# A change to a kernel

A Trainium2 kernel in Tile for eight cores. Each change is traced through the code before it is run; then its result is given, and at the end why.

## The inputs

From the reference program:

~~~python
kernel_name = 'mk_adaln_ffn_d1_seqx_r2_4e7306'
~~~

The reference program's inputs, by name, type and shape, before any split over the cores:

~~~text
x: bfloat16 [16, 512, 1024]
cond_1024: bfloat16 [16, 512]
L0_cond_W3: bfloat16 [512, 1024]
L0_cond_b3: bfloat16 [1024]
L0_cond_W2: bfloat16 [1024, 1024]
L0_cond_b2: bfloat16 [1024]
L0_ffn_W_base: bfloat16 [1024, 1024]
L0_ffn_b_base: bfloat16 [1024]
L0_ffn_A_s: bfloat16 [1024, 16]
L0_ffn_B_s: bfloat16 [16, 1024]
L0_ffn_A_r: bfloat16 [6, 1024, 16]
L0_ffn_B_r: bfloat16 [6, 16, 1024]
L0_ffn_W_router: bfloat16 [1024, 6]
L0_ffn_b_router: bfloat16 [6]
~~~

## The kernel

This version passes the check below.

~~~python
import concourse.bass as bass
from concourse import mybir
from concourse.libnrt import ArmIdentity, get_dma_mask_from_physical
from concourse.masks import make_identity
BF = mybir.dt.bfloat16
F32 = mybir.dt.float32
U32 = mybir.dt.uint32
ACT = mybir.ActivationFunctionType
ALU = mybir.AluOpType
AX = ("core_a", "core_b", "hbm")
N_ARMS = 128
EXPERTS, RANK, TOPK = 6, 16, 2
RALL = EXPERTS * RANK + RANK
HCOLS = RALL + 8
def input_shard_spec():
    return {"x": (AX, None, None), "cond_1024": (AX, None)}
def kernel(tc, ins, outs):
    nc = tc.nc
    out = outs[0]
    x = ins["x"]
    by_logical = {a.logical: a for a in (ArmIdentity(k, n=N_ARMS) for k in range(N_ARMS))}
    with (
        tc.sbuf_pool(name="const", bufs=1) as const,
        tc.sbuf_pool(name="big", bufs=4) as big,
        tc.sbuf_pool(name="work", bufs=2) as work,
        tc.psum_pool(name="acc", bufs=5) as accp,
        tc.psum_pool(name="tp", bufs=2) as tpp,
        tc.psum_pool(name="hp", bufs=1) as hpp,
    ):
        x_sb = [const.tile([128, 4, 4, 256], BF, name=f"x{b}") for b in range(2)]
        w2 = const.tile([128, 4, 2, 2, 512], BF, name="w2")
        wb = const.tile([128, 2, 4, 1024], BF, name="wb")
        a_sb = const.tile([128, 2, 4, HCOLS], BF, name="a_sb")
        b_sb = const.tile([RALL + 1, 1024], BF, name="b_sb")
        recv = const.tile([128, 8 * 7 * 1024], BF, name="recv")
        a_raw = const.tile([128, 2, EXPERTS + 1, 4 * RANK], BF, name="a_raw")
        r_raw = const.tile([128, 2, 4 * EXPERTS], BF, name="r_raw")
        identf = const.tile([128, 128], F32, name="identf")
        identb = const.tile([128, 128], BF, name="identb")
        condt = const.tile([128, 2, 4], BF, name="condt")
        b3t = const.tile([128, 4, 2], BF, name="b3t")
        b2b = const.tile([128, 2, 4], BF, name="b2b")
        b2t = const.tile([128, 2, 4], F32, name="b2t")
        brb = const.tile([128, 8], BF, name="brb")
        brt = const.tile([128, 8], F32, name="brt")
        iota = const.tile([128, 8], F32, name="iota")
        warm = const.tile([128, 512], BF, name="warm")
        qa = const.tile([128, 4, 2, 2], F32, name="qa")
        q512 = const.tile([128, 4, 2, 2], F32, name="q512")
        w3 = big.tile([128, 4, 4, 256], BF, name="w3", tag="big")
        xsrc = x.rearrange("b (t p) d -> b p t d", p=128)
        w2src = ins["L0_cond_W2"].rearrange("(j p r) f -> j p r f", p=128, r=2)
        w3src = ins["L0_cond_W3"].rearrange("(p k) d -> p k d", p=128)
        wbsrc = ins["L0_ffn_W_base"].rearrange("(h p m) n -> h p m n", p=128, m=4)
        arsrc = ins["L0_ffn_A_r"].rearrange("e (h p m) r -> h p e (m r)", p=128, m=4)
        assrc = ins["L0_ffn_A_s"].rearrange("(h p m) r -> p h (m r)", p=128, m=4)
        wrsrc = ins["L0_ffn_W_router"].rearrange("(h p m) e -> p h (m e)", p=128, m=4)
        def load_x(eng, b, j):
            eng.dma_start(x_sb[b][:, j], xsrc[b][:, :, 256 * j : 256 * j + 256])
        def load_w2(eng, j, h):
            eng.dma_start(w2[:, j, h], w2src[j][:, :, 512 * h : 512 * h + 512])
        def load_w3(eng, j):
            eng.dma_start(w3[:, j], w3src[:, :, 256 * j : 256 * j + 256])
        nc.scalar.dma_start(condt[:], ins["cond_1024"].rearrange("b (p k) -> p b k", p=128))
        nc.vector.memset(warm[:], 0.0)
        make_identity(nc, identf[:])
        nc.gpsimd.dma_start(b3t[:], ins["L0_cond_b3"].rearrange("(j p r) -> p j r", p=128, r=2))
        for j in range(4):
            load_x(nc.sync, 0, j)
            load_w3(nc.scalar if j < 2 else nc.sync, j)
            load_w2(nc.sync, j, 0)
        for j in range(4):
            load_w2(nc.sync, j, 1)
        nc.gpsimd.dma_start(b2b[:], ins["L0_cond_b2"].rearrange("(h p m) -> p h m", p=128, m=4))
        nc.vector.tensor_copy(identb[:], identf[:])
        nc.gpsimd.iota(iota[:], [[1, 8]], base=0, channel_multiplier=0, allow_small_or_imprecise_dtypes=True)
        nc.gpsimd.dma_start(
            brb[:, 0:EXPERTS], ins["L0_ffn_b_router"].rearrange("(o e) -> o e", o=1).to_broadcast([128, EXPERTS])
        )
        for h in range(2):
            nc.sync.dma_start(a_raw[:, h, 0:EXPERTS, :], arsrc[h])
        nc.sync.dma_start(a_raw[:, :, EXPERTS, :], assrc)
        nc.sync.dma_start(r_raw[:], wrsrc)
        nc.sync.dma_start(wb[:, 0], wbsrc[0])
        nc.sync.dma_start(wb[:, 1], wbsrc[1])
        nc.sync.dma_start(b_sb[0 : EXPERTS * RANK, :], ins["L0_ffn_B_r"].rearrange("e r n -> (e r) n"))
        nc.sync.dma_start(b_sb[EXPERTS * RANK : RALL, :], ins["L0_ffn_B_s"][:, :])
        nc.sync.dma_start(b_sb[RALL : RALL + 1, :], ins["L0_ffn_b_base"].rearrange("(o n) -> o n", o=1))
        for j in range(4):
            load_x(nc.sync, 1, j)
        nc.gpsimd.memset(a_sb[:, :, :, RALL + EXPERTS :], 0.0)
        for h in range(2):
            nc.gpsimd.tensor_copy(
                a_sb[:, h, :, 0:RALL].rearrange("p m (e r) -> p m e r", r=RANK),
                a_raw[:, h].rearrange("p e (m r) -> p m e r", r=RANK),
            )
        nc.gpsimd.tensor_copy(
            a_sb[:, :, :, RALL : RALL + EXPERTS], r_raw[:].rearrange("p h (m e) -> p h m e", e=EXPERTS)
        )
        nc.vector.tensor_copy(b2t[:], b2b[:])
        nc.vector.memset(brt[:], -3.0e38)
        nc.vector.tensor_copy(brt[:, 0:EXPERTS], brb[:, 0:EXPERTS])
        def q_embed(j):
            psq = hpp.tile([128, 2, 2], F32, name="psq", tag="ph")
            for r in range(2):
                for k in range(4):
                    nc.tensor.matmul(
                        psq[:, r, :], lhsT=w3[:, j, k, r : r + 255 : 2], rhs=condt[:, :, k], start=k == 0, stop=k == 3
                    )
            nc.vector.tensor_tensor(
                qa[:, j], psq[:], b3t[:, j].unsqueeze(2).to_broadcast([128, 2, 2]), ALU.add
            )
            nc.vector.tensor_scalar(qa[:, j], qa[:, j], 0.0, None, ALU.max)
            nc.vector.tensor_scalar(q512[:, j], qa[:, j], 512.0, None, ALU.mult)
        def transpose_x(b, j, xs):
            pst = tpp.tile([128, 512], F32, name="pst", tag="tp")
            for t in range(4):
                nc.tensor.transpose(
                    pst[:, 128 * t : 128 * t + 128], x_sb[b][:, j, t].bitcast(F32), identf[:]
                )
            view = pst[:].bitcast(BF).rearrange("p (n r) -> p r n", r=2)
            raw = work.tile([128, 2, 512], BF, name="raw", tag="raw")
            vs = work.tile([128, 2], F32, name="vs", tag="vs")
            for r in range(2):
                nc.scalar.activation(raw[:, r, :], view[:, r, :], ACT.Copy, accum_out=vs[:, r : r + 1])
            vq = work.tile([128, 2], F32, name="vq", tag="vq")
            nc.vector.tensor_tensor(vq[:], vs[:], qa[:, j, :, b], ALU.mult)
            for r in range(2):
                nc.vector.tensor_scalar(
                    xs[:, j, r, :], raw[:, r, :], q512[:, j, r, b : b + 1], vq[:, r : r + 1], ALU.mult, ALU.add
                )
        def s1_step(ps, xs, h, j, cols):
            n = cols.stop - cols.start
            for r in range(2):
                for m in range(4):
                    dst = ps[m * n // 512][:, m * n % 512 : m * n % 512 + n]
                    nc.tensor.matmul(
                        dst, lhsT=w2[:, j, h, r, m:512:4], rhs=xs[:, j, r, cols],
                        start=(j == 0 and r == 0 and m * n % 512 == 0),
                        stop=(j == 3 and r == 1 and (m + 1) * n % 512 == 0),
                    )
        def s1_evict(ps, yt, h, cols):
            n = cols.stop - cols.start
            for m in range(4):
                src = ps[m * n // 512][:, m * n % 512 : m * n % 512 + n]
                nc.scalar.activation(yt[:, h, m, cols], src, ACT.Relu, bias=b2t[:, h, m : m + 1])
        def s1_banks(n):
            return [accp.tile([128, 512], F32, name="s1", tag="acc") for _ in range(4 * n // 512)]
        def stage1_quarter(xs, yt, t):
            cols = slice(128 * t, 128 * t + 128)
            for h in range(2):
                ps = s1_banks(128)
                for j in range(4):
                    s1_step(ps, xs, h, j, cols)
                s1_evict(ps, yt, h, cols)
        def route(ph):
            lg = work.tile([128, 8], F32, name="lg", tag="lg")
            nc.vector.tensor_tensor(lg[:], ph[:, RALL : RALL + 8], brt[:], ALU.add)
            mx = work.tile([128, 8], F32, name="mx", tag="mx")
            nc.vector.max(mx[:], lg[:])
            nmx = work.tile([128, 1], F32, name="nmx", tag="nmx")
            nc.vector.tensor_scalar(nmx[:], mx[:, 0:1], -1.0, None, ALU.mult)
            ex = work.tile([128, 8], F32, name="ex", tag="ex")
            sm = work.tile([128, 1], F32, name="sm", tag="sm")
            nc.scalar.activation(ex[:], lg[:], ACT.Exp, bias=nmx[:], accum_out=sm[:])
            ix = work.tile([128, 8], U32, name="ix", tag="ix")
            nc.vector.max_index(ix[:], mx[:], lg[:])
            ixf = work.tile([128, 8], F32, name="ixf", tag="ixf")
            nc.vector.tensor_copy(ixf[:], ix[:])
            k0 = work.tile([128, 8], F32, name="k0", tag="k0")
            nc.vector.tensor_scalar(k0[:], iota[:], ixf[:, 0:1], None, ALU.is_equal)
            k1 = work.tile([128, 8], F32, name="k1", tag="k1")
            nc.vector.scalar_tensor_tensor(k1[:], iota[:], ixf[:, 1:2], k0[:], ALU.is_equal, ALU.add)
            rs = work.tile([128, 1], F32, name="rs", tag="rs")
            nc.vector.reciprocal(rs[:], sm[:])
            wt = work.tile([128, 8], F32, name="wt", tag="wt")
            nc.vector.scalar_tensor_tensor(wt[:], ex[:], rs[:], k1[:], ALU.mult, ALU.mult)
            hw = work.tile([128, RALL + 1], BF, name="hw", tag="hw")
            nc.vector.memset(hw[:, RALL : RALL + 1], 1.0)
            nc.vector.tensor_tensor(
                hw[:, 0 : EXPERTS * RANK].rearrange("p (e r) -> p e r", r=RANK),
                ph[:, 0 : EXPERTS * RANK].rearrange("p (e r) -> p e r", r=RANK),
                wt[:, 0:EXPERTS].unsqueeze(2).to_broadcast([128, EXPERTS, RANK]),
                ALU.mult,
            )
            nc.vector.tensor_copy(hw[:, EXPERTS * RANK : RALL], ph[:, EXPERTS * RANK : RALL])
            return hw
        def stage2(b, t, yt, last=False):
            tok = slice(128 * t, 128 * t + 128)
            ph = hpp.tile([128, HCOLS], F32, name="ph", tag="ph")
            for k in range(8):
                nc.tensor.matmul(
                    ph[:], lhsT=yt[:, k // 4, k % 4, tok], rhs=a_sb[:, k // 4, k % 4, :], start=k == 0, stop=k == 7
                )
            hw = route(ph)
            po = [accp.tile([128, 512], F32, name=f"po{n}", tag="acc") for n in range(2)]
            def main(n, ks):
                for k in ks:
                    nc.tensor.matmul(
                        po[n][:], lhsT=yt[:, k // 4, k % 4, tok], rhs=wb[:, k // 4, k % 4, 512 * n : 512 * n + 512],
                        start=k == 0, stop=False,
                    )
            def tail(n):
                nc.tensor.matmul(po[n][:], lhsT=hwt[:], rhs=b_sb[:, 512 * n : 512 * n + 512], start=False, stop=True)
                nc.vector.tensor_tensor(
                    ot[b][:, t, 512 * n : 512 * n + 512].rearrange("p (j d) -> p j d", d=256),
                    po[n][:].rearrange("p (j d) -> p j d", d=256),
                    x_sb[b][:, 2 * n : 2 * n + 2, t],
                    ALU.add,
                )
            main(0, range(8))
            main(1, range(3))
            pt = tpp.tile([RALL + 1, 128], BF, name="pt", tag="tp")
            nc.tensor.transpose(pt[:], hw[:], identb[:])
            hwt = work.tile([RALL + 1, 128], BF, name="hwt", tag="hwt")
            nc.scalar.copy(hwt[:], pt[:])
            if last:
                main(1, range(3, 5))
                tail(0)
                main(1, range(5, 8))
            else:
                main(1, range(3, 8))
                tail(0)
            tail(1)
        xs = [big.tile([128, 4, 2, 512], BF, name=f"xs{b}", tag="big") for b in range(2)]
        yt = [big.tile([128, 2, 4, 512], BF, name=f"yt{b}", tag="big") for b in range(2)]
        ot = [big.tile([128, 4, 1024], BF, name=f"ot{b}", tag="big") for b in range(2)]
        full = slice(0, 512)
        with tc.manual_schedule(engines={mybir.EngineType.PE}):
            wps = accp.tile([128, 512], F32, name="wps", tag="acc")
            for _ in range(10):
                nc.tensor.matmul(wps[:], lhsT=warm[:, 0:128], rhs=warm[:], start=True, stop=True)
            ps = s1_banks(512)
            q_embed(0)
            transpose_x(0, 0, xs[0])
            for j in range(4):
                if j < 3:
                    q_embed(j + 1)
                    transpose_x(0, j + 1, xs[0])
                s1_step(ps, xs[0], 0, j, full)
            s1_evict(ps, yt[0], 0, full)
            ps = s1_banks(512)
            for j in range(4):
                s1_step(ps, xs[0], 1, j, full)
            s1_evict(ps, yt[0], 1, full)
            stage2(0, 0, yt[0])
            for j in range(4):
                transpose_x(1, j, xs[1])
            stage2(0, 1, yt[0])
            stage1_quarter(xs[1], yt[1], 0)
            stage2(0, 2, yt[0])
            stage1_quarter(xs[1], yt[1], 1)
            stage2(0, 3, yt[0])
            stage2(1, 0, yt[1])
            stage1_quarter(xs[1], yt[1], 2)
            stage2(1, 1, yt[1])
            stage1_quarter(xs[1], yt[1], 3)
            stage2(1, 2, yt[1])
            stage2(1, 3, yt[1], last=True)
        oview = out.rearrange("(r b) (t p) d -> b t p r d", b=2, p=128)
        pieces = [(c, 0, 1024) for c in range(7)] + [(7, 0, 512), (7, 512, 512)]
        with tc.collective(replica_groups=[list(range(8))], shared_outs=[recv[:]], sems=len(pieces)) as cc:
            for arm in tc.SwitchCoreId([mybir.EngineType.Pool, mybir.EngineType.SP], n=N_ARMS):
                rank = arm.logical % 8
                base = arm.logical - rank
                dst = by_logical[base].pa
                if rank:
                    mask = get_dma_mask_from_physical(arm.pa.phys, dst.phys)
                    for sem, (c, c0, n) in zip(cc.sems, pieces):
                        at = 7 * 1024 * c + 7 * c0 + (rank - 1) * n
                        cc.remote_dma(
                            recv[:, at : at + n], ot[c // 4][:, c % 4, c0 : c0 + n], remote_sem=sem,
                            pid=dst.pnc, routing_id=dst.rid, dma_engine_mask=mask,
                        )
                else:
                    cc.wait_entry_barrier(synchronizes=[recv[:]])
                    inc = sum(
                        get_dma_mask_from_physical(by_logical[base + r].pa.phys, dst.phys).bit_count()
                        for r in range(1, 8)
                    )
                    landed = []
                    for sem, (c, c0, n) in zip(cc.sems, pieces):
                        at = 7 * 1024 * c + 7 * c0
                        landed.append(recv[:, at : at + 7 * n])
                        cc.wait_inc(sem, inc, acquire=[landed[-1]])
                    for got, (c, c0, n) in zip(landed, pieces):
                        to = oview[c // 4, c % 4][:, :, c0 : c0 + n]
                        nc.sync.dma_start(to[:, 0, :], ot[c // 4][:, c % 4, c0 : c0 + n])
                        nc.sync.dma_start(to[:, 1:8, :], got.rearrange("p (r n) -> p r n", n=n))
~~~

## The check

Each version is built for the chip and then run in the instruction-level simulator with its race detector on. The run must end, and the outputs must be finite and agree with the reference within bounds. A version can fail by a data race, a semaphore race, a deadlock, NaN or inf, wrong values, a read of memory that it has not written, or a refusal by the build. The simulator fills memory that was never written with NaN and refuses most reads of bytes that still belong to an earlier tile. Tile gives a tile its slot at its first write; tiles of one tag take their slots in the order in which the code first writes them, while other ready work may be reordered; a deadlock over slots is found when the kernel is built.

## Change 1, to the kernel above

~~~diff
--- before.py
+++ after.py
@@ -67,7 +67,7 @@
         nc.gpsimd.dma_start(b3t[:], ins["L0_cond_b3"].rearrange("(j p r) -> p j r", p=128, r=2))
         for j in range(4):
             load_x(nc.sync, 0, j)
-            load_w3(nc.scalar if j < 2 else nc.sync, j)
+            load_w3(nc.sync, j)
             load_w2(nc.sync, j, 0)
         for j in range(4):
             load_w2(nc.sync, j, 1)
@@ -112,22 +112,22 @@
             )
             nc.vector.tensor_scalar(qa[:, j], qa[:, j], 0.0, None, ALU.max)
             nc.vector.tensor_scalar(q512[:, j], qa[:, j], 512.0, None, ALU.mult)
-        def transpose_x(b, j, xs):
+        def transpose_x(b, j):
             pst = tpp.tile([128, 512], F32, name="pst", tag="tp")
             for t in range(4):
-                nc.tensor.transpose(
-                    pst[:, 128 * t : 128 * t + 128], x_sb[b][:, j, t].bitcast(F32), identf[:]
-                )
+                nc.tensor.transpose(pst[:, 128 * t : 128 * t + 128], x_sb[b][:, j, t].bitcast(F32), identf[:])
             view = pst[:].bitcast(BF).rearrange("p (n r) -> p r n", r=2)
-            raw = work.tile([128, 2, 512], BF, name="raw", tag="raw")
-            vs = work.tile([128, 2], F32, name="vs", tag="vs")
-            for r in range(2):
-                nc.scalar.activation(raw[:, r, :], view[:, r, :], ACT.Copy, accum_out=vs[:, r : r + 1])
-            vq = work.tile([128, 2], F32, name="vq", tag="vq")
-            nc.vector.tensor_tensor(vq[:], vs[:], qa[:, j, :, b], ALU.mult)
-            for r in range(2):
+            raw = [work.tile([128, 512], BF, name=f"raw{r}", tag=f"raw{r}") for r in range(2)]
+            vs = [work.tile([128, 1], F32, name=f"vs{r}", tag=f"vs{r}") for r in range(2)]
+            nc.scalar.activation(raw[0][:], view[:, 0, :], ACT.Copy, accum_out=vs[0][:])
+            nc.vector.tensor_scalar(raw[1][:], view[:, 1, :], 1.0, None, ALU.mult, ALU.add, accum_out=vs[1][:])
+            return raw, vs
+        def scale_x(b, j, raw, vs):
+            for r in (1, 0):
+                vq = work.tile([128, 1], F32, name=f"vq{r}", tag=f"vq{r}")
+                nc.vector.tensor_tensor(vq[:], vs[r][:], qa[:, j, r, b : b + 1], ALU.mult)
                 nc.vector.tensor_scalar(
-                    xs[:, j, r, :], raw[:, r, :], q512[:, j, r, b : b + 1], vq[:, r : r + 1], ALU.mult, ALU.add
+                    xs[b][:, j, r, :], raw[r][:], q512[:, j, r, b : b + 1], vq[:], ALU.mult, ALU.add
                 )
         def s1_step(ps, xs, h, j, cols):
             n = cols.stop - cols.start
@@ -143,16 +143,18 @@
             n = cols.stop - cols.start
             for m in range(4):
                 src = ps[m * n // 512][:, m * n % 512 : m * n % 512 + n]
-                nc.scalar.activation(yt[:, h, m, cols], src, ACT.Relu, bias=b2t[:, h, m : m + 1])
+                if m % 2:
+                    nc.vector.tensor_scalar(yt[:, h, m, cols], src, b2t[:, h, m : m + 1], 0.0, ALU.add, ALU.max)
+                else:
+                    nc.scalar.activation(yt[:, h, m, cols], src, ACT.Relu, bias=b2t[:, h, m : m + 1])
         def s1_banks(n):
             return [accp.tile([128, 512], F32, name="s1", tag="acc") for _ in range(4 * n // 512)]
-        def stage1_quarter(xs, yt, t):
+        def stage1_quarter(t, h):
             cols = slice(128 * t, 128 * t + 128)
-            for h in range(2):
-                ps = s1_banks(128)
-                for j in range(4):
-                    s1_step(ps, xs, h, j, cols)
-                s1_evict(ps, yt, h, cols)
+            ps = s1_banks(128)
+            for j in range(4):
+                s1_step(ps, xs[1], h, j, cols)
+            s1_evict(ps, yt[1], h, cols)
         def route(ph):
             lg = work.tile([128, 8], F32, name="lg", tag="lg")
             nc.vector.tensor_tensor(lg[:], ph[:, RALL : RALL + 8], brt[:], ALU.add)
@@ -185,80 +187,147 @@
             )
             nc.vector.tensor_copy(hw[:, EXPERTS * RANK : RALL], ph[:, EXPERTS * RANK : RALL])
             return hw
-        def stage2(b, t, yt, last=False):
-            tok = slice(128 * t, 128 * t + 128)
-            ph = hpp.tile([128, HCOLS], F32, name="ph", tag="ph")
-            for k in range(8):
-                nc.tensor.matmul(
-                    ph[:], lhsT=yt[:, k // 4, k % 4, tok], rhs=a_sb[:, k // 4, k % 4, :], start=k == 0, stop=k == 7
-                )
-            hw = route(ph)
-            po = [accp.tile([128, 512], F32, name=f"po{n}", tag="acc") for n in range(2)]
-            def main(n, ks):
+        class Chunk:
+            def __init__(self, c, segs=((0, 512), (512, 512))):
+                self.b, self.t, self.segs = c // 4, c % 4, segs
+                self.tok = slice(128 * self.t, 128 * self.t + 128)
+                self.ph, self.po = None, {}
+            def lhs(self, k):
+                return yt[self.b][:, k // 4, k % 4, self.tok]
+            def low(self, ks=range(8)):
+                if self.ph is None:
+                    self.ph = hpp.tile([128, HCOLS], F32, name="ph", tag="ph")
                 for k in ks:
                     nc.tensor.matmul(
-                        po[n][:], lhsT=yt[:, k // 4, k % 4, tok], rhs=wb[:, k // 4, k % 4, 512 * n : 512 * n + 512],
+                        self.ph[:], lhsT=self.lhs(k), rhs=a_sb[:, k // 4, k % 4, :], start=k == 0, stop=k == 7
+                    )
+                if ks[-1] == 7:
+                    self.hw = route(self.ph)
+            def main(self, i, ks=range(8)):
+                c0, n = self.segs[i]
+                if i not in self.po:
+                    self.po[i] = accp.tile([128, 512], F32, name="po", tag="acc")
+                for k in ks:
+                    nc.tensor.matmul(
+                        self.po[i][:, 0:n], lhsT=self.lhs(k), rhs=wb[:, k // 4, k % 4, c0 : c0 + n],
                         start=k == 0, stop=False,
                     )
-            def tail(n):
-                nc.tensor.matmul(po[n][:], lhsT=hwt[:], rhs=b_sb[:, 512 * n : 512 * n + 512], start=False, stop=True)
+            def turn(self):
+                pt = tpp.tile([RALL + 1, 128], BF, name="pt", tag="tp")
+                nc.tensor.transpose(pt[:], self.hw[:], identb[:])
+                self.hwt = work.tile([RALL + 1, 128], BF, name="hwt", tag="hwt")
+                nc.scalar.copy(self.hwt[:], pt[:])
+            def tail(self, i):
+                c0, n = self.segs[i]
+                po = self.po[i][:, 0:n]
+                nc.tensor.matmul(po, lhsT=self.hwt[:], rhs=b_sb[:, c0 : c0 + n], start=False, stop=True)
                 nc.vector.tensor_tensor(
-                    ot[b][:, t, 512 * n : 512 * n + 512].rearrange("p (j d) -> p j d", d=256),
-                    po[n][:].rearrange("p (j d) -> p j d", d=256),
-                    x_sb[b][:, 2 * n : 2 * n + 2, t],
+                    ot[self.b][:, self.t, c0 : c0 + n].rearrange("p (j d) -> p j d", d=256),
+                    po.rearrange("p (j d) -> p j d", d=256),
+                    x_sb[self.b][:, c0 // 256 : (c0 + n) // 256, self.t],
                     ALU.add,
                 )
-            main(0, range(8))
-            main(1, range(3))
-            pt = tpp.tile([RALL + 1, 128], BF, name="pt", tag="tp")
-            nc.tensor.transpose(pt[:], hw[:], identb[:])
-            hwt = work.tile([RALL + 1, 128], BF, name="hwt", tag="hwt")
-            nc.scalar.copy(hwt[:], pt[:])
-            if last:
-                main(1, range(3, 5))
-                tail(0)
-                main(1, range(5, 8))
-            else:
-                main(1, range(3, 8))
-                tail(0)
-            tail(1)
-        xs = [big.tile([128, 4, 2, 512], BF, name=f"xs{b}", tag="big") for b in range(2)]
-        yt = [big.tile([128, 2, 4, 512], BF, name=f"yt{b}", tag="big") for b in range(2)]
-        ot = [big.tile([128, 4, 1024], BF, name=f"ot{b}", tag="big") for b in range(2)]
+        xs, yt, ot = [], [], []
+        for b in range(2):
+            xs.append(big.tile([128, 4, 2, 512], BF, name=f"xs{b}", tag="big"))
+            yt.append(big.tile([128, 2, 4, 512], BF, name=f"yt{b}", tag="big"))
+        for b in range(2):
+            ot.append(big.tile([128, 4, 1024], BF, name=f"ot{b}", tag="big"))
         full = slice(0, 512)
+        lo, hi = range(4), range(4, 8)
+        third = ((0, 512), (512, 256), (768, 256))
+        c = [Chunk(i, third if i > 5 else ((0, 512), (512, 512))) for i in range(8)]
         with tc.manual_schedule(engines={mybir.EngineType.PE}):
             wps = accp.tile([128, 512], F32, name="wps", tag="acc")
-            for _ in range(10):
+            for _ in range(6):
                 nc.tensor.matmul(wps[:], lhsT=warm[:, 0:128], rhs=warm[:], start=True, stop=True)
             ps = s1_banks(512)
-            q_embed(0)
-            transpose_x(0, 0, xs[0])
+            def prepare(j):
+                got = transpose_x(0, j)
+                q_embed(j)
+                scale_x(0, j, *got)
+            prepare(0)
             for j in range(4):
                 if j < 3:
-                    q_embed(j + 1)
-                    transpose_x(0, j + 1, xs[0])
+                    prepare(j + 1)
                 s1_step(ps, xs[0], 0, j, full)
             s1_evict(ps, yt[0], 0, full)
             ps = s1_banks(512)
             for j in range(4):
                 s1_step(ps, xs[0], 1, j, full)
             s1_evict(ps, yt[0], 1, full)
-            stage2(0, 0, yt[0])
-            for j in range(4):
-                transpose_x(1, j, xs[1])
-            stage2(0, 1, yt[0])
-            stage1_quarter(xs[1], yt[1], 0)
-            stage2(0, 2, yt[0])
-            stage1_quarter(xs[1], yt[1], 1)
-            stage2(0, 3, yt[0])
-            stage2(1, 0, yt[1])
-            stage1_quarter(xs[1], yt[1], 2)
-            stage2(1, 1, yt[1])
-            stage1_quarter(xs[1], yt[1], 3)
-            stage2(1, 2, yt[1])
-            stage2(1, 3, yt[1], last=True)
+            c[0].low(lo)
+            c[0].main(0, lo)
+            c[0].main(1, lo)
+            c[0].low(hi)
+            c[0].main(0, hi)
+            scale_x(1, 0, *transpose_x(1, 0))
+            c[0].main(1, hi)
+            scale_x(1, 1, *transpose_x(1, 1))
+            c[0].turn()
+            c[1].low()
+            c[0].tail(0)
+            c[0].tail(1)
+            c[1].main(0)
+            c[1].main(1, lo)
+            scale_x(1, 2, *transpose_x(1, 2))
+            c[1].turn()
+            c[2].low()
+            c[1].main(1, hi)
+            c[1].tail(0)
+            c[1].tail(1)
+            scale_x(1, 3, *transpose_x(1, 3))
+            c[2].main(0)
+            c[2].main(1, lo)
+            c[2].turn()
+            c[3].low()
+            c[2].main(1, hi)
+            c[2].tail(0)
+            c[2].tail(1)
+            c[3].main(0)
+            c[3].turn()
+            c[3].main(1)
+            c[3].tail(0)
+            c[3].tail(1)
+            stage1_quarter(0, 0)
+            stage1_quarter(0, 1)
+            stage1_quarter(1, 0)
+            c[4].low()
+            stage1_quarter(1, 1)
+            c[4].turn()
+            c[4].main(0)
+            c[4].tail(0)
+            c[5].low()
+            c[4].main(1)
+            c[4].tail(1)
+            c[5].turn()
+            stage1_quarter(2, 0)
+            c[5].main(0)
+            c[5].tail(0)
+            stage1_quarter(2, 1)
+            c[5].main(1)
+            c[5].tail(1)
+            c[6].low()
+            stage1_quarter(3, 0)
+            c[6].turn()
+            c[6].main(0)
+            c[6].tail(0)
+            c[6].main(1)
+            c[6].tail(1)
+            stage1_quarter(3, 1)
+            c[6].main(2)
+            c[6].tail(2)
+            c[7].low()
+            c[7].main(0)
+            c[7].main(1)
+            c[7].turn()
+            c[7].main(2, lo)
+            c[7].tail(0)
+            c[7].tail(1)
+            c[7].main(2, hi)
+            c[7].tail(2)
         oview = out.rearrange("(r b) (t p) d -> b t p r d", b=2, p=128)
-        pieces = [(c, 0, 1024) for c in range(7)] + [(7, 0, 512), (7, 512, 512)]
+        pieces = [(i, 0, 1024) for i in range(5)] + [(i, *seg) for i in (5, 6, 7) for seg in c[i].segs]
         with tc.collective(replica_groups=[list(range(8))], shared_outs=[recv[:]], sems=len(pieces)) as cc:
             for arm in tc.SwitchCoreId([mybir.EngineType.Pool, mybir.EngineType.SP], n=N_ARMS):
                 rank = arm.logical % 8
@@ -266,10 +335,10 @@
                 dst = by_logical[base].pa
                 if rank:
                     mask = get_dma_mask_from_physical(arm.pa.phys, dst.phys)
-                    for sem, (c, c0, n) in zip(cc.sems, pieces):
-                        at = 7 * 1024 * c + 7 * c0 + (rank - 1) * n
+                    for sem, (i, c0, n) in zip(cc.sems, pieces):
+                        at = 7 * 1024 * i + 7 * c0 + (rank - 1) * n
                         cc.remote_dma(
-                            recv[:, at : at + n], ot[c // 4][:, c % 4, c0 : c0 + n], remote_sem=sem,
+                            recv[:, at : at + n], ot[i // 4][:, i % 4, c0 : c0 + n], remote_sem=sem,
                             pid=dst.pnc, routing_id=dst.rid, dma_engine_mask=mask,
                         )
                 else:
@@ -279,11 +348,11 @@
                         for r in range(1, 8)
                     )
                     landed = []
-                    for sem, (c, c0, n) in zip(cc.sems, pieces):
-                        at = 7 * 1024 * c + 7 * c0
+                    for sem, (i, c0, n) in zip(cc.sems, pieces):
+                        at = 7 * 1024 * i + 7 * c0
                         landed.append(recv[:, at : at + 7 * n])
                         cc.wait_inc(sem, inc, acquire=[landed[-1]])
-                    for got, (c, c0, n) in zip(landed, pieces):
-                        to = oview[c // 4, c % 4][:, :, c0 : c0 + n]
-                        nc.sync.dma_start(to[:, 0, :], ot[c // 4][:, c % 4, c0 : c0 + n])
+                    for got, (i, c0, n) in zip(landed, pieces):
+                        to = oview[i // 4, i % 4][:, :, c0 : c0 + n]
+                        nc.sync.dma_start(to[:, 0, :], ot[i // 4][:, i % 4, c0 : c0 + n])
                         nc.sync.dma_start(to[:, 1:8, :], got.rearrange("p (r n) -> p r n", n=n))
~~~

### Trace

1. The diff in order.
 - `load_w3` always uses `nc.sync`.
 - `transpose_x` returns `raw`/`vs` as two tiles each (tags raw0, raw1, vs0, vs1). Parity 1 is copied by VectorE `tensor_scalar` with `accum_out`.
 - The new `scale_x` holds the `vq` product and the write of `xs[b]` (tags vq0, vq1).
 - `s1_evict` sends odd m to VectorE.
 - `stage1_quarter(t, h)` does one half.
 - `stage2` becomes class `Chunk` with `low`, `main`, `turn`, `tail` and segments. PSUM tags acc, tp, ph stay.
 - The tiles `xs`, `yt`, `ot` are built by appending. `third` applies to chunks 6 and 7, and there are 6 warm-up matmuls.
 - The PE order is rewritten.
 - `pieces` grows, and loop name `c` becomes `i`.

2. Loads. Each `w3[:, j]` still has one writing DMA before `q_embed(j)` reads `w3[:, j, k, ...]`. Only the issuing queue moves, and Tile makes the wait.

3. Is the VectorE copy legal? `view[:, 1, :]` is bf16 in PSUM at a 2-byte offset, step 2. The Trainium skill's PSUM page allows VectorE reads of any dtype at element alignment. The output is SBUF bf16, the only PSUM input is one tensor, and `accum_out=vs[1]` is F32 [128,1]. Op0 multiplies by 1.0, and the `ALU.add` with scalar2 None names the reduction. The result is the token sum that ScalarE's accumulator gave. How the builder takes scalar2=None beside op1 is not printed, so a small residue stays there.

4. Do ScalarE and VectorE collide on the `pst` bank? They both read it, and even two reads collide on hardware. Both reads are of one tile, and Tile serializes same-bank accesses by two engines within a tensor. The same holds in `s1_evict` for n=128: m=0..3 sit at columns 0, 128, 256, 384 of one bank, with m=1,3 on VectorE. For n=512 each m has its own bank. Closed by the bank tracker.

5. Values of the new eviction: `(src + b2t) max 0.0` equals Relu with bias. `b2t` is an F32 [128,1] pointer and lies fully written before use. In `scale_x`, r=1 then r=0 each use `qa[:, j, r, b:b+1]` and `q512[:, j, r, b:b+1]`. In `prepare(j)`, `q_embed(j)` precedes `scale_x`, so both are written first. For b=1 all four j were embedded earlier. Equal to the former formula.

6. Names. `c` is now a list. In `pieces`, `c[i].segs` reads the enclosing list, and the arm loops bind `i, c0, n`, leaving `c` intact. `Chunk.__init__` has its own `c`. `yt`, `ot`, `xs` are resolved by closure when methods run, after their lists are filled. `ks[-1]` is 3 for `lo`, and 7 for `hi` and for `range(8)`. `route` thus runs once per chunk.

7. Slots of tag big (4), in order of first writes: w3, xs0, yt0, then xs1, because `scale_x(1, 0, ...)` precedes `c[0].tail(0)`. That fills four. ot0 comes fifth and can take w3's slot, last read in `q_embed(3)`. yt1 comes in `stage1_quarter(0, 0)` and can take xs0's slot, last read by the h=1 stage. ot1 comes at `c[4].tail(0)`. Does it need yt0's slot, and is yt0 finished? Its last read is `c[3].main(1)`, earlier in PE order. No release lies behind its waiter.

8. Slots of tag acc (5 banks). wps and four s1 banks fill five. The second `ps` takes wps's bank plus three evicted ones. `c[0].main(0, lo)` can take the fourth evicted bank, and `c[0].main(1, lo)` waits for an h=1 eviction, whose matmuls are already issued. Afterwards at most two po are open for c0..c3. In the middle, c[4] holds one po at a time. At the end c[7] opens po 0, 1, 2: three banks. No PE instruction waits on a later one.

9. Tag ph (1 bank): four psq, each read by VectorE at once, then ph per chunk. `c[0].low(lo)` opens ph and `c[0].low(hi)` closes it, with no other ph between. `c[1].low()` waits for `route` of c0, which needs no later PE work. Tag tp (2): pst and pt are each evicted by ScalarE or VectorE with no dependence on later PE work. PSUM totals 5+2+1 = 8 banks.

10. Accumulation bits. ph, po0, po1 interleave but lie in different banks, and `start=k == 0` occurs once for each. For thirds, `self.po[i][:, 0:n]` uses a separate tile per segment. In quarters, only m=0 at j=0, r=0 clears the bank, as its group is the first issued there, and the others overwrite where bits are clear. Sound by the skill's first idiom.

11. Can work tiles get their slots? hw (2): each `turn` precedes the next `low`. hwt (2): c0 turn, c0 tails, c1 turn, and so on. c6's `tail(2)` precedes c7's `turn`. raw0/raw1: `scale_x` follows its transpose at once.

12. Is yt written before each `low`? c0 `lo` reads only h=0, and `hi` reads h=1 after its evict is traced. c4 needs quarters (0,0) and (0,1), both before `c[4].low()`. (1,1) precedes `c[5].low()`, (2,1) precedes `c[6].low()`, (3,1) precedes `c[7].low()`. xs1 j=3 is scaled before `c[2].main(0)`, ahead of every quarter.

13. Are all segments finished? c0..c5 get main 0 and 1 for k 0..7 and tails 0, 1. c6 and c7 get 0, 1, 2. The residual for (512, 256) is `x_sb[:, 2:3, t]`, shape [128,1,256], and for (768, 256) it is 3:4. Both match ot and po.

14. Transfers. Pieces: 5 + 2 + 3 + 3 = 13, with 13 sems, zipped alike on both sides. Chunk 7: offsets 50176+0, +3584, +5376, with sizes 3584, 1792, 1792, ending at 57344, recv's width. Rank 7 of the last piece: 55552+6*256 = 57088, plus 256 = 57344. Chunk 5 splits at 35840 and 39424, ending at 43008, where chunk 6 starts. Each semaphore gets one DMA from each of seven ranks, and `inc` sums the same masks. No foreign increment can meet a wait.

15. SBUF bytes, padded to 32. Const: 49152 (x, w2, wb) + 1920 + 2048 + 114688 + 1792 + 96 + 512 + 256 + 224 + 1024 + 128 = 171840. big 32768 gives 204608. work: raw 4096, vs/vq 256, eight [128,8] tags 512, three [128,1] tags 192, hw 512, hwt 512 = 6080. Total 210688 against about 212,800: about 2,100 bytes remain, and growth is 128.

16. Weighing. No step ends in a fault. The riskiest new access is VectorE beside ScalarE on one PSUM bank, closed by Tile's serialization of one tensor's bank. After it comes the slot order of big, closed by `c[3].main(1)` standing before `c[4].tail(0)`. A small doubt stays with the form of the accumulating `tensor_scalar` and with 13 collective semaphores. The forecast is that the version passes.

Verdict before the run: it passes the check (chance of passing: 86 in 100).

### Result

The version passed the check.

## Why change 1 passed

A near version read memory that it had not written, or went out of bounds:

~~~text
concourse.bass_interp.WorkerFailure: Worker process crashed during simulation: 1 (exit code 1), 2 (exit code 1), 3 (exit code 1), 4 (exit code 1), 5 (exit code 1), 6 (exit code 1), 7 (exit code 1), 8 (exit code 1)
Worker 1 raised RuntimeError: Attempt to read data for sbuf tensor qa_131 (id: 25) accessed memory that's uninitialized
(The other workers' errors are in this exception's `raised`, and on stderr.)
~~~

From that version to this one:

~~~diff
--- before.py
+++ after.py
@@ -122,4 +122,6 @@
             nc.scalar.activation(raw[0][:], view[:, 0, :], ACT.Copy, accum_out=vs[0][:])
             nc.vector.tensor_scalar(raw[1][:], view[:, 1, :], 1.0, None, ALU.mult, ALU.add, accum_out=vs[1][:])
+            return raw, vs
+        def scale_x(b, j, raw, vs):
             for r in (1, 0):
                 vq = work.tile([128, 1], F32, name=f"vq{r}", tag=f"vq{r}")
@@ -241,10 +243,12 @@
                 nc.tensor.matmul(wps[:], lhsT=warm[:, 0:128], rhs=warm[:], start=True, stop=True)
             ps = s1_banks(512)
-            transpose_x(0, 0)
-            q_embed(0)
+            def prepare(j):
+                got = transpose_x(0, j)
+                q_embed(j)
+                scale_x(0, j, *got)
+            prepare(0)
             for j in range(4):
                 if j < 3:
-                    transpose_x(0, j + 1)
-                    q_embed(j + 1)
+                    prepare(j + 1)
                 s1_step(ps, xs[0], 0, j, full)
             s1_evict(ps, yt[0], 0, full)
@@ -258,7 +262,7 @@
             c[0].low(hi)
             c[0].main(0, hi)
-            transpose_x(1, 0)
+            scale_x(1, 0, *transpose_x(1, 0))
             c[0].main(1, hi)
-            transpose_x(1, 1)
+            scale_x(1, 1, *transpose_x(1, 1))
             c[0].turn()
             c[1].low()
@@ -267,5 +271,5 @@
             c[1].main(0)
             c[1].main(1, lo)
-            transpose_x(1, 2)
+            scale_x(1, 2, *transpose_x(1, 2))
             c[1].turn()
             c[2].low()
@@ -273,5 +277,5 @@
             c[1].tail(0)
             c[1].tail(1)
-            transpose_x(1, 3)
+            scale_x(1, 3, *transpose_x(1, 3))
             c[2].main(0)
             c[2].main(1, lo)
~~~

The change moves the transpose of x ahead of `q_embed(j)`, while the scaling of x needs `qa[:, j]`, which only `q_embed(j)` writes. That is where the version could most easily have broken.

The lines that keep it right are `return raw, vs` with `def scale_x(b, j, raw, vs)`, and the order in `prepare`: `got = transpose_x(0, j)`, `q_embed(j)`, `scale_x(0, j, *got)`. The transpose runs early, and the read of `qa` is still traced after its write.

The near version had no such split. Its `transpose_x(0, 0)` went on into the `vq` product, which reads `qa`, and `q_embed(0)` came one line later. At that point nothing had written `qa`, so there was no write for the read to wait on. The message says exactly this: a read of `qa_131` that is "uninitialized". The first such read is likely the `tensor_tensor` into `vq1`.

The rule is that, between accesses of one tile in straight code, Tile draws a dependency only from an access traced earlier. It comes from how Tile works, and the message bears it out. For b=1 every `qa[:, j]` was already written by the four calls of `prepare`. In the kernel before the change, `q_embed(0)` stood before `transpose_x(0, 0, xs[0])`.

On a chip. No chip run of this version is shown, and a pass in the simulator leaves that open.

The trace in hindsight. The forecast was right. Step 5 decided it: it states that `q_embed(j)` precedes `scale_x` in `prepare(j)`, which is the order the near version lacked, and that all four j are embedded before b=1. One clause is loose: step 11 says that `scale_x` follows its transpose at once, but in `prepare` the call `q_embed(j)` stands between them; no other `raw` tile is written there, so its conclusion holds. The recount gives 210688 bytes of SBUF against about 212,800, recv ending at 57344, 13 pieces, and 8 PSUM banks, as the trace has them. Step 16 ranked the shared PSUM bank as riskiest, though the `qa` order is the risk a run has shown. The pass settles the two doubts left open in steps 3 and 16 for the build and simulator: the accumulating `tensor_scalar` with None as second scalar, and the 13 collective semaphores. Both had rested on builder behaviour that is not printed.

To carry over. When a change moves one helper call ahead of another in a Tile kernel, list every tile the moved helper reads and check that its writer is still traced before that read; Tile adds no wait for a write that comes later.
